# A change to a kernel

A Trainium2 kernel in raw Bass. Each change is traced through the code before it is run; then its result is given, and at the end why.

## The inputs

From the reference program:

~~~python
kernel_name = 'mk_hybrid_d2_jaxref_r8_12bae8'
~~~

The reference program's inputs, by name, type and shape:

~~~text
L0_attn_a_x: float32 [2, 512, 512]
L0_attn_a_w_q: float32 [512, 512]
L0_attn_a_w_k: float32 [512, 512]
L0_attn_a_w_v: float32 [512, 512]
L0_attn_a_w_o: float32 [512, 512]
L0_attn_b_W_in: float32 [2048, 512]
L0_attn_b_conv_w: float32 [1024, 4]
L0_attn_b_conv_b: float32 [1024]
L0_attn_b_W_x: float32 [64, 1024]
L0_attn_b_W_dt: float32 [1024, 32]
L0_attn_b_b_dt: float32 [1024]
L0_attn_b_A_log: float32 [1024, 16]
L0_attn_b_D: float32 [1024]
L0_attn_b_W_out: float32 [512, 1024]
L0_ffn_w_gate: float32 [1376, 512]
L0_ffn_b_gate: float32 [1376]
L0_ffn_w_up: float32 [1376, 512]
L0_ffn_b_up: float32 [1376]
L0_ffn_w_down: float32 [512, 1376]
L0_ffn_b_down: float32 [512]
L1_attn_a_wq: float32 [4096, 512]
L1_attn_a_wk: float32 [1024, 512]
L1_attn_a_wv: float32 [1024, 512]
L1_attn_a_wo: float32 [512, 4096]
L1_attn_b_w_gate: float32 [1376, 512]
L1_attn_b_w_up: float32 [1376, 512]
L1_attn_b_w_down: float32 [512, 1376]
L1_ffn_route_w: float32 [8, 512]
L1_ffn_A: float32 [8, 16, 512]
L1_ffn_Bw: float32 [8, 512, 16]
~~~

## The kernel

This version passes the check below. Parts that the changes do not touch are left out, as marked.

~~~python
from contextlib import ExitStack
import numpy as np
import concourse.bass as bass
from concourse import mybir
F32 = mybir.dt.float32
F32R = mybir.dt.float32r
I32 = mybir.dt.int32
BF16 = mybir.dt.bfloat16
ALU = mybir.AluOpType
ACT = mybir.ActivationFunctionType
AX = mybir.AxisListType
P = 128
B, L, H = 2, 512, 512
TT, HC = L // P, H // P
INTER = 1376
FK = -(-INTER // P)
D_IN, N_ST, R_DT, K_CONV = 1024, 16, 32, 4
DT = D_IN // P
A_HEADS, A_DK = 32, 16
G_KV, G_REP, G_HD = 8, 4, 128
GH = G_KV * G_REP
# ... lines 22 to 28 stand in the diff
TOPK = INTER // 2
TK_W = [512, 512, INTER - 1024]
LN_EPS, RMS_EPS = 1e-5, 1e-6
RING, RING_IN = 8, 4
HL = L // 2
QS = 8
NG = 4
SEG = HL + 1
G_RING = 3
def unit_names():
# ... lines 39 to 43 left out
    names += [(w, h) for h in range(G_KV * G_REP) for w in ("gq", "go")]
# ... lines 45 to 82 left out
def item_units(item):
    kind = item[0]
    if kind == "attn_qkv":
        return [("aq", m) for m in range(HC)] + [("ak", m) for m in range(HC)] + [("av", c) for c in range(HC)]
    if kind == "attn_out":
        return [("ao", c) for c in range(HC)]
    if kind == "fproj":
        return [("fg", item[2]), ("fu", item[2])]
    if kind == "fdown":
        return [("fd", item[2])]
    if kind == "mproj":
        return [("mx", i) for i in range(DT)]
    if kind == "mback":
        i = item[2]
        return ([("mg", i)] if i < DT else []) + ([("mo", i - 1)] if i else [])
    if kind == "gqa":
        out = [("gv", i) for i in range(2 * HC)] + [("gk", 0), ("gq", 0), ("gq", 1)]
        for h in range(GH):
            if h + 2 < GH:
                out.append(("gq", h + 2))
            if (h + 3) % G_REP == 0 and h + 3 < GH:
                out.append(("gk", (h + 3) // G_REP))
            if h % G_REP == 0 and h:
                out += [("go", h - G_REP + r) for r in range(G_REP)]
        return out + [("go", GH - G_REP + r) for r in range(G_REP)]
# ... lines 108 to 128 stand in the diff
        out[name] = (at, at + w)
        at += w
    return out, at
CONST, CONST_W = columns([("ident", P), ("mask", P), ("key_scale", P), ("cos", L), ("sin", L), ("rev", E)])
SMALL, SMALL_W = columns([("b_gate", FK), ("b_up", FK), ("conv_w", DT * K_CONV), ("conv_b", DT), ("b_dt", DT), ("D", DT),
                          ("A_log", DT * N_ST), ("W_x", DT * 64), ("W_dt", D_IN), ("route_A", HC * (E * R_LORA + E)), ("Bw", H)])
# ... lines 135 to 142 stand in the diff
g_v g_v_kept g_k g_q g_swap g_cos g_rot g_roped g_q_high g_k_split g_q_split g_scores g_shift g_exp g_p g_turned g_pT_act g_pT_dve
g_values g_hi g_lo g_out
l_h l_read l_wh l_turned l_kept l_out
k_bits k_cand k_count k_mask k_gate k_up k_silu k_up_kept k_abs k_masked k_turned k_hi k_lo k_acc
# ... lines 147 to 157 left out
def hybrid_layers(nc, x_d, units_d, const_d, small_d, bdown_d, out_d):
# ... lines 159 to 166 left out
    with ExitStack() as ctx:
# ... lines 168 to 171 left out
        stack_in = [s["a_stack_in_0"], s["a_stack_in_1"], s["a_stack_in_2"]]
        x_in = [s["x_in_0"], s["x_in_1"]]
        bc_in = [s["m_bc_in_0"], s["m_bc_in_1"]]
        max_in = [s["a_max_in_0"], s["a_max_in_1"]]
        stack_out = [s["a_stack_out_0"], s["a_stack_out_1"]]
# ... lines 177 to 185 left out
        x = sb("x_sb", [P, B, TT, H])
        hT_hi = sb("hT_hi", [P, B, HC, L], F32R)
        hT_lo = sb("hT_lo", [P, B, HC, L], F32R)
# ... lines 189 to 201 left out
        def cut(stage, words, parts=1, dt=F32):
            at = cuts.get(stage, 0)
            cuts[stage] = at + words
            base, size = areas["rows" if stage in ("n", "l", "m_rows") else "stages"]
            assert cuts[stage] <= size, (stage, cuts[stage])
# ... lines 207 to 223 stand in the diff
        m_bc = cut("m", 2 * N_ST * HL, 2 * N_ST)
        m_e, m_l, m_dt = cut("m_rows", 2 * HL, 2), cut("m_rows", 2 * HL, 2), cut("m_rows", 4 * HL, 4)
        m_v, m_dtx = cut("m", 2 * HL, 2), cut("m", 2 * HL, 2)
        m_dA, m_st = cut("m", 2 * NG * SEG, 2 * NG), cut("m", G_RING * NG * SEG, G_RING * NG)
# ... lines 228 to 237 left out
        g_k_hi, g_k_lo = f_hi, f_lo
        g_q_hi, g_q_lo = cut("g", 1024, 2, F32R), cut("g", 1024, 2, F32R)
        g_s0 = cut("g", P)
        g_pr = cut("g", TT * (TT + 1) // 2 * P)
# ... lines 242 to 248 stand in the diff
        k_s, k_u, k_abs = cut("k", TT * INTER, TT), cut("k", TT * INTER, TT), cut("k", TT * INTER, TT)
        k_eq = cut("k", INTER)
        k_junk = cut("k", INTER, 2, BF16)
        k_sign = k_eq[:, :].bitcast(BF16)
# ... lines 253 to 258 left out
        l_whT = cut("l", L)
        l_eq, l_rank, l_hot = cut("l", TT * E, TT), cut("l", TT * E, TT), cut("l", TT * E, TT)
        l_max, l_first = cut("l", TT), cut("l", TT)
        ps = ctx.enter_context(nc.psum_tensor("ps", [P, 8, 512], F32))
        def col(name, lo=0, hi=None):
            a, b = (CONST if name in CONST else SMALL)[name]
            t = const if name in CONST else small
            return t[:, a + lo:(a + hi if hi is not None else b)]
# ... lines 267 to 273 stand in the diff
            def did(ins, sem=None):
                sem = step if sem is None else sem
                ins.then_inc(sem, 1)
                made[sem.name] = made.get(sem.name, 0) + 1
                eng.wait_ge(sem, made[sem.name])
            def go(ins, sem=None):
                sem = step if sem is None else sem
                ins.then_inc(sem, 1)
                made[sem.name] = made.get(sem.name, 0) + 1
            def own(sem, back):
                if made.get(sem.name, 0) > back:
                    eng.wait_ge(sem, made[sem.name] - back)
            def need(sem, k=1):
                seen[sem.name] = seen.get(sem.name, 0) + k
                eng.wait_ge(sem, seen[sem.name])
            def reuse(name, sem, depth=1, step=1):
                uses[name] = uses.get(name, 0) + 1
                if uses[name] > depth:
                    eng.wait_ge(sem, step * (uses[name] - depth))
# ... lines 293 to 298 left out
            return dict(did=did, go=go, own=own, need=need, reuse=reuse, f_reuse=f_reuse, skip_f=skip_f)
        block = ctx.enter_context(nc.Block())
        @block.sync
        def _(sp):
            c = counting(sp)
            sp.dma_start(x[:, 0], x_d[0].rearrange("(t p) h -> p t h", p=P)).then_inc(x_in[0], 16)
            sp.dma_start(const[:, :], const_d).then_inc(s["const_in"], 16)
            at = {"u": 0, "bc": 0}
            def load_units(upto):
                while at["u"] < min(upto, len(order)):
                    u = at["u"]
                    if u >= RING_IN:
                        sp.wait_ge(s["unit_split"], u - RING_IN + 1)
                    sp.dma_start(w_in[:, u % RING_IN], units_d[UNIT_AT[order[u]]]).then_inc(unit_in[u % RING_IN], 16)
                    at["u"] += 1
            def load_bc(b, half, q):
                for r in (q * QS, q * QS + 4, N_ST + q * QS, N_ST + q * QS + 4):
                    sp.dma_start(m_bc[:, r:r + 4], bc_d[b, r:r + 4, half * HL:(half + 1) * HL].partition_broadcast(P))\
                        .then_inc(bc_in[q], 16)
            load_units(RING_IN)
            sp.dma_start(x[:, 1], x_d[1].rearrange("(t p) h -> p t h", p=P)).then_inc(x_in[1], 16)
            sp.dma_start(small[:, :], small_d).then_inc(s["small_in"], 16)
            sp.dma_start(bdown[:, :], bdown_d.partition_broadcast(P)).then_inc(s["bdown_in"], 16)
            for n, it in enumerate(items):
                nxt = first_unit[n] + len(item_units(it))
                b = it[1]
                if it[0] == "attn_qkv":
                    load_units(first_unit[n] + 2 * HC)
                    for qk in range(2):
                        for m in range(HC):
                            if qk:
# ... lines 330 to 358 stand in the diff
                    sp.wait_ge(s["m_bc_out"], 16 * (b + 1))
                    load_bc(b, 0, 0)
                    load_bc(b, 0, 1)
                elif it[0] == "scan" and it[2:] in ((0, DT - 1, 1), (1, 0, 0)):
                    load_units(first_unit[n] + RING_IN)
                    left = it[4] * QS // NG
                    sp.wait_ge(s["m_u"], (2 * b + 1) * DT * N_ST // NG - left)
                    sp.wait_ge(s["m_hc"], (2 * b + 1) * DT * N_ST // NG - left)
# ... lines 367 to 370 left out
            for b in range(B):
                sp.wait_ge(s["x_added"], row_done[b])
                sp.dma_start(out_d[b].rearrange("(t p) h -> p t h", p=P), x[:, b]).then_inc(s["x_out"], 16)
            sp.wait_ge(s["x_out"], 16 * B)
        @block.gpsimd
        def _(pool):
            c = counting(pool)
            need = c["need"]
            at, ropes = {"u": 0}, {"all": 0, "q": 0}
            pool.wait_ge(s["const_in"], 16)
            def split_units(upto):
                while at["u"] < min(upto, len(order)):
                    u = at["u"]
# ... lines 384 to 387 left out
                    c["did"](nc.gpsimd.tensor_scalar(w_hi[:, r], raw, 1.0, 1.0, ALU.mult, ALU.mult), s["unit_hi"])
                    c["did"](nc.gpsimd.tensor_tensor(w_lo[:, r], raw, w_hi[:, r].bitcast(F32), ALU.subtract), s["unit_split"])
                    at["u"] += 1
            for n, it in enumerate(items):
                if it[0] == "topk":
                    split_units(first_unit[n] + 2 * len(TK_W) * HC)
                    for t in range(TT):
                        need(s["k_mask"])
                        c["did"](nc.gpsimd.tensor_tensor(k_s[:, t], k_u[:, t], k_abs[:, t], ALU.mult), s["k_masked"])
                    split_units(first_unit[n] + len(item_units(it)))
                elif it[0] == "gqa":
                    names = item_units(it)
                    for k, name in enumerate(names):
                        if name[0] not in ("gk", "gq"):
                            continue
# ... lines 403 to 405 left out
                        c["did"](nc.gpsimd.tensor_tensor(sw, sw, col("sin"), ALU.mult), s["g_rot"])
                        ropes["all"] += 1
                        if name[0] == "gq":
                            need(s["g_q_high"])
                            r = ropes["q"] % 2
                            c["did"](nc.gpsimd.tensor_tensor(g_q_lo[:, r], g_qk[:, r], g_q_hi[:, r].bitcast(F32), ALU.subtract), s["g_q_split"])
# ... lines 412 to 414 left out
                    split_units(first_unit[n] + len(item_units(it)))
        @block.tensor
        def _(pe):
            c = counting(pe)
# ... lines 419 to 425 stand in the diff
                drains[sem.name] = drains.get(sem.name, 0) + 1
                drained[bank] = (sem, drains[sem.name])
                return ps[:, bank]
            def mm(out, lhsT, rhs, start, stop, sem=None):
                ins = T.matmul(out, lhsT, rhs, start=start, stop=stop)
                if sem is not None:
                    ins.then_inc(sem, 1)
                elif at["owed"]:
                    ins.then_inc(s["unit_used"], at["owed"])
                    at["owed"] = 0
            def mm3(out, lhi, llo, rhi, rlo, start, stop, sem=None):
                mm(out, llo, rhi, start, False)
                mm(out, lhi, rlo, False, False)
                mm(out, lhi, rhi, False, stop, sem)
            def turn(out, in_, sem=None):
                ins = T.transpose(out, in_, ident)
                if sem is not None:
                    ins.then_inc(sem, 1)
            def unit(name, ahead=0):
                u = at["u"] + ahead
# ... lines 446 to 448 left out
            def release(k=1):
                at["u"] += k
                at["owed"] += k
            def project(bank_ap, name, b, sem):
                hi, lo = unit(name)
                for k in range(HC):
                    w = slice(k * P, (k + 1) * P)
# ... lines 456 to 458 left out
            def rows(bank_ap, names, src_hi, src_lo, t, width, sem):
                for k in range(HC):
                    hi, lo = unit(names[k], k)
                    w = slice(t * P, (t + 1) * P)
                    mm3(bank_ap[:, 0:width], src_hi[:, k, w], src_lo[:, k, w], hi[:, 0:width], lo[:, 0:width],
                        k == 0, k == HC - 1, sem if k == HC - 1 else None)
            def turn_tiles(src, turned, drain):
                for k in range(HC):
                    o = claim(k, drain)
                    for t in range(TT):
                        turn(o[:, t * P:(t + 1) * P], src[:, t, k * P:(k + 1) * P], turned if t == TT - 1 else None)
# ... lines 470 to 473 left out
            def attn_qkv(b):
                for w in ("aq", "ak"):
                    for m in range(HC):
                        project(claim(4 + m % 2, s["a_lo"]), (w, m), b, s["a_proj"])
                for t in range(TT):
                    rows(claim(t, s["a_v_kept"]), [("av", k) for k in range(HC)], hT_hi[:, b], hT_lo[:, b], t, H, s["a_v"])
                release(HC)
# ... lines 481 to 528 stand in the diff
                need(s["o_lo"], HC)
                for t in range(TT):
                    rows(claim(4 + t % 2, s["x_added"]), [("ao", k) for k in range(HC)], a_oT_hi, a_oT_lo, t, H, s["a_out"])
                release(HC)
            def down(name, k, last, split, acc, kp=P):
                need(split)
                hi, lo = unit(name)
                for t in range(TT):
                    if k == 0:
                        claim(t, s["x_added"])
                    w = slice(t * P, (t + 1) * P)
# ... lines 540 to 542 left out
            def fproj(b, k):
                project(claim(4, s["f_gated"]), ("fg", k), b, s["f_gate"])
                project(claim(5, s["f_mul"]), ("fu", k), b, s["f_up"])
            def fdown(b, k):
                down(("fd", k), k, FK - 1, s["f_split"], s["f_acc"])
            def mproj(b):
                for i in range(DT):
                    project(claim(4 + i % 2, s["m_pad"]), ("mx", i), b, s["m_proj"])
            def mssm(b):
                need(s["m_silu"], DT)
                claim(6, s["m_ssm_kept"])
                for t in range(TT):
                    for i in range(DT):
                        mm(ps[:, 6, t * 64:(t + 1) * 64], m_xs[:, i, t * P:(t + 1) * P], col("W_x", i * 64, (i + 1) * 64),
                           i == 0, i == DT - 1, s["m_ssm"] if (t, i) == (TT - 1, DT - 1) else None)
            def mturn(b):
                need(s["m_rows"])
                o = claim(7, s["m_rows_kept"])
                for t in range(TT):
                    turn(o[0:64, t * P:(t + 1) * P], m_ssm[:, t], s["m_turned"] if t == TT - 1 else None)
            def scan_first(b):
                need(s["m_rows_kept"])
            def scan(b, half, i, q):
                def time_steps(i):
                    o = claim(6, s["m_dt_clip"])
                    for r in range(2):
                        mm(o[:, r * HL:(r + 1) * HL], col("W_dt", (i + r) * P, (i + r + 1) * P)[0:R_DT],
# ... lines 570 to 574 left out
                if q == 0:
                    if i % 2 and i + 1 < DT:
                        time_steps(i + 1)
                    claim(7, s["m_y_kept"])
                for g in range(q * QS // NG, (q + 1) * QS // NG):
                    need(s["m_hc"])
                    slot = scan_group(b, half, i, g) % G_RING * NG
                    for r in range(NG):
                        st = g * NG + r
                        mm(ps[:, 7, 0:HL], ident, m_st[:, slot + r, 1:SEG], st == 0, st == N_ST - 1, s["m_y"] if r == NG - 1 else None)
            def mback(b, i):
                if i < DT:
                    project(claim(4 + i % 2, s["f_gated"]), ("mg", i), b, s["f_gate"])
# ... lines 588 to 590 left out
            def gqa(b):
                for half in range(2):
                    for t in range(TT):
                        rows(claim(t, s["g_v_kept"]), [("gv", half * HC + k) for k in range(HC)], hT_hi[:, b], hT_lo[:, b], t, 512, s["g_v"])
                    release(HC)
                def claim_rope(bank):
                    o = claim(bank, s["g_swap"])
                    drains["g_swap"] += 1
                    drained[bank] = (s["g_swap"], drains["g_swap"])
# ... lines 600 to 604 left out
                def scores(h):
# ... lines 606 to 610 left out
                    for t in range(TT):
                        bank, at_s = g_bank[t]
# ... lines 613 to 666 left out
            def lora(b):
                for t in range(TT):
                    o = claim(4 + t // 2, s["l_read"]) if t % 2 == 0 else ps[:, 4 + t // 2]
                    a, w = t % 2 * EW, slice(t * P, (t + 1) * P)
# ... lines 671 to 674 left out
                o = claim(6, s["l_kept"])
                for t in range(TT):
                    turn(o[:, t * P:(t + 1) * P], l_wh[:, t], s["l_turned"] if t == TT - 1 else None)
                need(s["l_kept"])
                for t in range(TT):
                    mm(claim(t, s["x_added"]), l_whT[:, t * P:(t + 1) * P], col("Bw"), True, True, s["l_out"])
            def topk(b):
                for j, w in enumerate(TK_W):
                    for kind, sem, drain, bank in (("tg", s["k_gate"], s["k_silu"], 0), ("tu", s["k_up"], s["k_up_kept"], 4)):
                        for t in range(TT):
                            rows(claim(bank + t, drain), [(kind, j, k) for k in range(HC)], hT_hi[:, b], hT_lo[:, b], t, w, sem)
                        release(HC)
                need(s["k_masked"], TT)
                for k in range(FK + 1):
                    if k < FK:
                        kp = min(P, INTER - k * P)
                        o = claim(4 + k % 2, s["k_lo"])
                        for t in range(TT):
                            turn(o[0:kp, t * P:(t + 1) * P], k_s[:, t, k * P:k * P + kp], s["k_turned"] if t == TT - 1 else None)
# ... lines 694 to 705 left out
        def _(act):
            c = counting(act, s["act_step"])
            did, go, need, reuse = c["did"], c["go"], c["need"], c["reuse"]
            A = nc.scalar.activation
            heads_done = {"g": 0, "swap": 0, "counts": 0}
            def ln(b):
                need(s["ln_stat"])
                did(A(sd[:, :], mv[:, :, 1], ACT.Sqrt, bias=eps[:, 0:1]), s["ln_sqrt"])
                for k in range(HC):
                    need(s["ln_turned"])
                    did(A(hT_hi[:, b, k], ps[:, k], ACT.Copy), s["ln_hi"])
# ... lines 717 to 743 stand in the diff
                    did(A(a_oT_hi[:, k], ps[:, k], ACT.Copy), s["o_hi"])
            def fmul(b, k):
                need(s["f_gate"])
                reuse("f_g", s["f_mul"])
                did(A(f_g[:, :], ps[:, 4], ACT.Silu, bias=col("b_gate", k, k + 1)), s["f_gated"])
            def mproj(b):
                need(s["m_pad_zero"])
                for i in range(DT + 1):
                    if i < DT:
                        need(s["m_proj"])
                        reuse("m_pad", s["m_conv"], 2)
                        did(A(m_pad[:, i % 2, K_CONV - 1:K_CONV - 1 + L], ps[:, 4 + i % 2], ACT.Copy), s["m_pad"])
                    if i:
                        need(s["m_conv"])
                        did(A(m_xs[:, i - 1], m_acc[:, (i - 1) % 2], ACT.Silu), s["m_silu"])
            def mssm(b):
                need(s["m_rms_in"])
                did(A(m_rms, m_rms, ACT.Sqrt, bias=eps[:, 1:2]), s["m_rms_sqrt"])
            def mturn(b):
                need(s["m_turned"])
                did(A(m_ssmT[0:64, :], ps[0:64, 7], ACT.Copy), s["m_rows_kept"])
            def scan(b, half, i, q):
                def time_steps(i):
                    need(s["m_dt_pre"])
                    reuse("m_e", s["m_dt_sub"])
                    for r in range(2):
                        did(A(m_e[:, r], ps[:, 6, r * HL:(r + 1) * HL], ACT.Abs, bias=col("b_dt", i + r, i + r + 1)))
                    did(A(m_e, m_e, ACT.Exp, scale=-1.0), s["m_dt_exp"])
                    did(A(m_l, m_e, ACT.Ln, bias=1.0), s["m_dt_ln"])
# ... lines 773 to 776 left out
                for g in range(q * QS // NG, (q + 1) * QS // NG):
# ... lines 778 to 780 left out
                    for r in range(NG):
                        st = i * N_ST + g * NG + r
                        go(A(m_dA[:, n % 2 * NG + r, 1:SEG], m_dt[:, i % 4], ACT.Exp, scale=negA[:, st:st + 1]), s["m_dA"])
                if q == 0 and i % 2 and i + 1 < DT:
                    time_steps(i + 1)
            def mback(b, i):
                if i < DT:
                    need(s["f_gate"])
                    reuse("f_g", s["f_mul"])
                    did(A(f_g[:, :], ps[:, 4 + i % 2], ACT.Silu), s["f_gated"])
            def gqa(b):
                for half in range(2):
                    for t in range(TT):
                        need(s["g_v"])
                        did(A(g_v[:, t, half * 512:(half + 1) * 512], ps[:, t], ACT.Copy), s["g_v_kept"])
                def swap(bank):
                    need(s["g_cos"])
                    reuse("g_sw", s["g_roped"], 2)
                    sw = g_sw[:, heads_done["swap"] % 2]
                    heads_done["swap"] += 1
                    did(A(sw[0:64, :], ps[64:128, bank], ACT.Copy), s["g_swap"])
                    did(A(sw[64:128, :], ps[0:64, bank], ACT.Copy), s["g_swap"])
                def exp(t):
                    bank, at_s = g_bank[t]
# ... lines 805 to 808 left out
                    did(A(g_p[t], g_s0 if t == 0 else ps[:, bank, at_s:at_s + (t + 1) * P], ACT.Exp, bias=g_sh[:, t:t + 1],
                          scale=G_HD ** -0.5, accum_out=g_sum[:, t:t + 1]), s["g_exp"])
# ... lines 811 to 846 left out
            def topk(b):
                lo = 0
                for w in TK_W:
                    for t in range(TT):
                        need(s["k_gate"])
                        did(A(k_s[:, t, lo:lo + w], ps[:, t, 0:w], ACT.Silu), s["k_silu"])
                        did(A(k_abs[:, t, lo:lo + w], k_s[:, t, lo:lo + w], ACT.Abs), s["k_abs"])
                    lo += w
                first = heads_done["counts"]
                def one_bit(counts, cands):
                    act.wait_ge(s["k_cand"], cands + 1)
                    for r in range(2):
                        A(k_sign[:, r * INTER:(r + 1) * INTER], k_abs[:, 2 + r], ACT.Sign, bias=k_cand.bitcast(F32)[:, 2 + r:3 + r], scale=-1.0,
# ... lines 860 to 866 left out
                for k in range(FK):
# ... lines 868 to 870 left out
                    did(A(f_hi[0:kp, k % 2], ps[0:kp, 4 + k % 2], ACT.Copy), s["k_hi"])
# ... lines 872 to 874 left out
            for n, it in enumerate(items):
                if n == 1:
                    act.wait_ge(s["small_in"], 16)
                    did(A(negA[:, :], col("A_log"), ACT.Exp), s["negA_exp"])
# ... lines 879 to 884 left out
        def _(dve):
            c = counting(dve, s["dve_step"])
            did, go, need, reuse = c["did"], c["go"], c["need"], c["reuse"]
            V = nc.vector
            done = {"g": 0, "bits": 0, "cands": 0, "swap": 0}
            own, held = c["own"], []
            def split(hi, lo, src, sem):
                did(V.tensor_copy(hi, src))
                did(V.tensor_tensor(lo, src, hi.bitcast(F32), ALU.subtract), sem)
            def add_rows(b, t, bank):
                go(V.tensor_tensor(x[:, b, t], x[:, b, t], ps[:, bank], ALU.add), s["x_added"])
            def ln(b):
                own(s["x_added"], 0)
                for t in range(TT):
                    go(V.bn_stats(stat[:, t], x[:, b, t]))
                own(s["dve_step"], 0)
                for t in range(TT - 1):
                    go(V.bn_aggr(mv[:, t], stat[:, t]))
                did(V.bn_aggr(mv[:, TT - 1], stat[:, TT - 1]), s["ln_stat"])
                need(s["ln_sqrt"])
                did(V.reciprocal(sd[:, :], sd[:, :]))
                for t in range(TT):
                    go(V.tensor_scalar(xn[:, t], x[:, b, t], mv[:, t, 0:1], sd[:, t:t + 1], ALU.subtract, ALU.mult), s["ln_rows"])
                for k in range(HC):
                    need(s["ln_hi"])
                    go(V.tensor_tensor(hT_lo[:, b, k], ps[:, k], hT_hi[:, b, k].bitcast(F32), ALU.subtract), s["ln_lo"])
            def attn_qkv(b):
# ... lines 912 to 953 stand in the diff
                    did(V.tensor_tensor(a_oT_lo[:, k], ps[:, k], a_oT_hi[:, k].bitcast(F32), ALU.subtract), s["o_lo"])
                for t in range(TT):
                    need(s["a_out"])
                    add_rows(b, t, 4 + t % 2)
# ... lines 958 to 961 left out
            def fmul(b, k):
# ... lines 963 to 967 left out
                did(V.scalar_tensor_tensor(f_s[:, :], ps[:, 5], col("b_up", k, k + 1), f_g[:, :], ALU.add, ALU.mult), s["f_mul"])
# ... lines 969 to 973 left out
            def mproj(b):
                did(V.memset(m_pad[:, :, 0:K_CONV - 1], 0.0), s["m_pad_zero"])
                for i in range(DT):
# ... lines 977 to 981 left out
                    did(V.tensor_scalar(acc, m_pad[:, i % 2, 0:L], w[0], col("conv_b", i, i + 1), ALU.mult, ALU.add))
                    for j in range(1, K_CONV):
                        did(V.scalar_tensor_tensor(acc, m_pad[:, i % 2, j:j + L], w[j], acc, ALU.mult, ALU.add),
                            s["m_conv"] if j == K_CONV - 1 else None)
            def mssm(b):
                need(s["m_ssm"])
                did(V.tensor_copy(m_ssm, ps[:, 6, 0:TT * 64].rearrange("p (t f) -> p t f", t=TT)), s["m_ssm_kept"])
                did(V.tensor_tensor(m_sq, m_ssm, m_ssm, ALU.mult))
                parts = ((0, R_DT), (R_DT, R_DT + N_ST), (R_DT + N_ST, R_DT + 2 * N_ST))
                for k, (lo, hi) in enumerate(parts):
                    ms = m_rms[:, k * TT:(k + 1) * TT]
                    did(V.reduce_sum(ms, m_sq[:, :, lo:hi], AX.X))
                    did(V.tensor_scalar(ms, ms, 1.0 / (hi - lo), None, ALU.mult), s["m_rms_in"] if k == 2 else None)
                need(s["m_rms_sqrt"])
                did(V.reciprocal(m_rms, m_rms))
                for k, (lo, hi) in enumerate(parts):
                    did(V.tensor_tensor(m_ssm[:, :, lo:hi], m_ssm[:, :, lo:hi], across(m_rms[:, k * TT:(k + 1) * TT], hi - lo),
                                        ALU.mult), s["m_rows"] if k == 2 else None)
            def scan(b, half, i, q):
                tokens = slice(half * HL, (half + 1) * HL)
                def time_steps_1(i):
                    need(s["m_dt_exp"])
                    for r in range(2):
                        go(V.tensor_scalar(m_dt[:, i % 4 + r], ps[:, 6, r * HL:(r + 1) * HL], col("b_dt", i + r, i + r + 1), 0.0,
                                           ALU.add, ALU.max), s["m_dt_clip"] if r else None)
                    did(V.tensor_scalar(m_v, m_e, 1.0, 1.0, ALU.add, ALU.subtract))
                    did(V.tensor_tensor(m_v, m_v, m_e, ALU.subtract))
                def time_steps_2(i):
                    dt = m_dt[:, i % 4:i % 4 + 2]
                    need(s["m_dt_ln"])
                    did(V.tensor_tensor(m_v, m_l, m_v, ALU.subtract), s["m_dt_sub"])
                    did(V.tensor_tensor(dt, dt, m_v, ALU.add))
                    did(V.tensor_tensor(m_dtx, dt, m_xs[:, i:i + 2, tokens], ALU.mult), s["m_dtx"])
# ... lines 1015 to 1019 left out
                def inputs(half, i, g):
                    n = scan_group(b, half, i, g)
                    slot = n % G_RING * NG
# ... lines 1023 to 1026 left out
                    if half:
                        at = i * N_ST + g * NG
# ... lines 1029 to 1031 left out
                def following(g):
                    at = (half * DT + i) * (N_ST // NG) + g + 1
# ... lines 1034 to 1041 left out
                for g in range(q * QS // NG, (q + 1) * QS // NG):
                    n = scan_group(b, half, i, g)
                    slot, dA = n % G_RING * NG, n % 2 * NG
# ... lines 1045 to 1061 left out
                    if half == 0:
                        at = i * N_ST + g * NG
# ... lines 1064 to 1079 left out
            def gqa(b):
                def times_cos(out, bank, sem):
# ... lines 1082 to 1099 left out
                def top(t, src=None):
                    bank, at_s = g_bank[t]
                    return V.reduce_max(g_max[:, t:t + 1], ps[:, bank, at_s:at_s + (t + 1) * P] if src is None else src, AX.X)
                def shifts(t):
                    pair = slice(t, t + 2)
# ... lines 1105 to 1181 left out
            def topk(b):
# ... lines 1183 to 1195 left out
                def one_bit(j, cands, steps, counts):
# ... lines 1197 to 1202 left out
                    V.tensor_scalar(k_ok[:, 0:2], k_cnt[:, 0:2], TOPK - 0.5, -1.0, ALU.is_lt, ALU.mult).then_inc(s["k_bits"], 1)
                    dve.wait_ge(s["k_count"], counts + 2)
                    V.tensor_scalar(k_ok[:, 2:4], k_sum, 2.0 * TOPK - INTER - 0.5, -1.0, ALU.is_lt, ALU.mult).then_inc(s["k_bits"], 1)
# ... lines 1206 to 1265 left out
def unit_block(name, w):
    def out_tile(m, rows):
        part = np.zeros((P, H), np.float32)
        part[:rows.shape[0]] = rows
        return part.T.reshape(HC, P, P).transpose(1, 0, 2).reshape(P, HC * P)
    def in_rows(cols):
        part = np.zeros((P, 512), np.float32)
        part[:cols.shape[1], :cols.shape[0]] = cols.T
        return part
    kind, k = name[0], name[1]
    r = slice(k * P, (k + 1) * P)
    if kind in ("aq", "ak", "fg", "fu", "mx", "gq", "gk"):
# ... lines 1278 to 1282 left out
    if kind in ("av", "ao", "fd", "mo", "go", "td"):
# ... lines 1284 to 1346 left out
~~~

## The check

Each version is built for the chip and then run in the instruction-level simulator with its race detector on. The run must end, and the outputs must be finite and agree with the reference within bounds. A version can fail by a data race, a semaphore race, a deadlock, NaN or inf, wrong values, a read of memory that it has not written, or a refusal by the build. The simulator fills memory that was never written with NaN and refuses most reads of bytes that still belong to an earlier tile.

## Change 1, to the kernel above

~~~diff
--- before.py
+++ after.py
@@ -22,7 +22,9 @@
 SYS, IMG = 35, 107
 E, R_LORA = 8, 16
 EW = E * R_LORA + E
-A_LEAD = 3
+A_QUADS = A_HEADS // 4
+A_ROWS = 3 * A_DK
+A_LAG = 6
 A_VW = 32
 BITS = 5
 ARENA = 19300
@@ -108,21 +110,8 @@
     if kind == "topk":
         return [(w, j, c) for j in range(len(TK_W)) for w in ("tg", "tu") for c in range(HC)] + [("td", k) for k in range(FK)]
     return []
-def attention_banks():
-    banks, n = {}, 0
-    for g in range(-A_LEAD, A_HEADS):
-        for r in range(TT):
-            if g + A_LEAD < A_HEADS:
-                banks[g + A_LEAD, r] = n % 2
-                n += 1
-            if r == 1 and turns_maxima(g):
-                banks["maxima", (g + 1) // 2] = n % 2
-                n += 1
-    return banks
 def scan_group(b, half, i, g):
     return ((2 * b + half) * DT + i) * (N_ST // NG) + g
-def turns_maxima(g):
-    return g % 2 == 1 and 0 <= (g + 1) // 2 < A_HEADS // 2
 def columns(widths):
     at, out = 0, {}
     for name, w in widths:
@@ -135,8 +124,8 @@
 SEMS = """const_in small_in bdown_in x_in_0 x_in_1 x_out unit_in_0 unit_in_1 unit_in_2 unit_in_3
 unit_hi unit_split unit_used consts_ready eps_set negA_exp dve_step act_step x_added
 ln_stat ln_sqrt ln_rows ln_turned ln_hi ln_lo
-a_proj a_hi a_lo a_stack_out_0 a_stack_out_1 a_stack_in_0 a_stack_in_1 a_stack_in_2 a_v a_v_kept a_ones
-a_scores a_max a_max_split a_max_turned a_max_rows a_max_in_0 a_max_in_1 a_scores_T a_exp a_values a_quad_kept a_quad_turned a_normed o_turned o_hi o_lo a_out
+a_proj a_hi a_lo a_stack_out_0 a_stack_out_1 a_stack_in_0 a_stack_in_1 a_stack_in_2 a_v a_v_kept a_ones a_kept_ones
+a_scores a_max a_max_split a_max_turned a_max_rows a_max_in_0 a_max_in_1 a_ones_in a_scores_T a_exp a_values a_quad_kept a_quad_turned a_normed o_turned o_hi o_lo a_out
 f_gate f_up f_gated f_mul f_split f_acc
 m_proj m_pad_zero m_pad m_conv m_silu m_ssm m_ssm_kept m_rms_in m_rms_sqrt m_rows m_turned m_rows_kept m_bc_out m_bc_in_0 m_bc_in_1
 m_dt_pre m_dt_exp m_dt_ln m_dt_clip m_dt_sub m_dtx m_dA m_u m_h m_hc m_y m_y_kept
@@ -207,17 +196,17 @@
             t = nc.alloc_sbuf_tensor_at(f"{stage}_{at}", [P, words * 4 // mybir.dt.size(dt)], dt, offset=base + 4 * at, align_bytes=4)
             return t[:, :] if parts == 1 else t[:, :].rearrange("p (a c) -> p a c", a=parts)
         xn = cut("n", TT * H, TT)
-        a_hi, a_lo = cut("a", 1024, 2, F32R), cut("a", 1024, 2, F32R)
         a_v = cut("a", TT * A_HEADS * A_VW, TT)
         a_q, a_k = cut("a", 3 * 1024, 6, F32R), cut("a", 3 * 1024, 6, F32R)
+        a_hi, a_lo = a_q[:, 4:6], a_k[:, 4:6]
         a_o = cut("a", TT * H, TT)
-        a_max = cut("a", 16, 2)
-        a_max_hl = cut("a", 32, 2, F32R)
+        a_max = cut("a", 32, 2)
+        a_max_hl = cut("a", 64, 2, F32R)
         a_max_T = cut("a", 2 * P, 2)
         a_inv = cut("a", 16)
         a_quad = cut("a", L)
         cuts["a_out"] = cuts["a"]
-        a_pT = cut("a", 2 * TT * L, 2)
+        a_pT = cut("a", 8 * L, 8)
         a_oT_hi, a_oT_lo = cut("a_out", HC * L, HC, F32R), cut("a_out", HC * L, HC, F32R)
         m_xs = cut("m", DT * L, DT)
         cuts["m_front"] = cuts["m"]
@@ -242,7 +231,6 @@
         g_p = [g_pr[:, t * (t + 1) // 2 * P:(t + 1) * (t + 2) // 2 * P] for t in range(TT)]
         g_bank = [(0, 0), (0, P), (1, 0), (2, 0)]
         g_out_bank = [6, 3, 7, 3]
-        a_bank = attention_banks()
         g_pT = cut("g", TT * L, TT)
         g_a_hi, g_a_lo = cut("g", G_REP * L, G_REP, F32R), cut("g", G_REP * L, G_REP, F32R)
         g_max, g_sh, g_sum, g_inv = cut("g", TT), cut("g", TT), cut("g", TT), cut("g", TT)
@@ -267,7 +255,7 @@
         def across(ap, n):
             return ap.unsqueeze(ap.ndim).broadcast_to(list(ap.shape) + [n])
         ident = col("ident")
-        stack_d = nc.dram_tensor("stack_scratch", (B, 2, 4, A_HEADS, A_DK, L), F32, kind="Internal").ap()
+        stack_d = nc.dram_tensor("stack_scratch", (B, 2, 3, A_HEADS, A_DK, L), F32, kind="Internal").ap()
         bc_d = nc.dram_tensor("bc_scratch", (B, 2 * N_ST, L), F32, kind="Internal").ap()
         def counting(eng, step=None):
             made, seen, uses = {}, {}, {}
@@ -330,29 +318,35 @@
                                 load_units(first_unit[n] + 2 * HC + m + 1)
                             for part, sem, src in ((0, s["a_hi"], a_hi), (1, s["a_lo"], a_lo)):
                                 c["need"](sem)
-                                for r in range(2):
-                                    slot = 2 * part + r if qk == 0 else 2 * r + part
+                                for slot in (((0, 1), (2,)), ((0, 2), (1,)))[qk][part]:
                                     sp.dma_start(stack_d[b, qk, slot, 8 * m:8 * m + 8].rearrange("h r t -> (h r) t"), src[:, m % 2].bitcast(F32))\
                                         .then_inc(stack_out[m % 2], 16)
                     load_units(nxt)
                 elif it[0] == "attn_heads":
                     for r in range(2):
-                        sp.wait_ge(stack_out[r], 4 * 16 * HC * (b + 1))
-                    def load_pair(j):
+                        sp.wait_ge(stack_out[r], 3 * 16 * HC * (b + 1))
+                    def load_quad(j):
                         if j > 2:
-                            sp.wait_ge(s["a_scores_T"], 2 * A_HEADS * b + 4 * (j - 2))
+                            sp.wait_ge(s["a_scores_T"], 4 * A_HEADS * b + 16 * (j - 2))
                         for qk, dst in ((0, a_q), (1, a_k)):
-                            for h in range(2):
-                                sp.dma_start(dst[0:64, j % 3 * 2 + h].bitcast(F32), stack_d[b, qk, :, 2 * j + h])\
+                            for h in range(4):
+                                row = h % 2 * 64
+                                sp.dma_start(dst[row:row + A_ROWS, j % 3 * 2 + h // 2].bitcast(F32), stack_d[b, qk, :, 4 * j + h])\
                                     .then_inc(stack_in[j % 3], 16)
-                    for j in range(3):
-                        load_pair(j)
-                    for j in range(A_HEADS // 2):
+                    load_quad(0)
+                    c["need"](s["a_ones"])
+                    for row in (A_ROWS, 64 + A_ROWS):
+                        sp.dma_start(a_k[row:row + 2].bitcast(F32), a_quad[0:2].unsqueeze(1).broadcast_to([2, 6, L])).then_inc(s["a_ones_in"], 16)
+                    load_quad(1)
+                    load_quad(2)
+                    for j in range(A_QUADS):
                         c["need"](s["a_max_rows"])
-                        sp.dma_start(a_q[64:66, j % 3 * 2:j % 3 * 2 + 2].rearrange("p s t -> p (s t)").bitcast(F32), a_max_T[0:16, j % 2])\
-                            .then_inc(max_in[j % 2], 16)
-                        if 1 <= j and j + 2 < A_HEADS // 2:
-                            load_pair(j + 2)
+                        for h in range(2):
+                            row = h * 64 + A_ROWS
+                            sp.dma_start(a_q[row:row + 2, j % 3 * 2:j % 3 * 2 + 2].rearrange("p s t -> p (s t)").bitcast(F32),
+                                         a_max_T[16 * h:16 * h + 16, j % 2]).then_inc(max_in[j % 2], 16)
+                        if 1 <= j and j + 2 < A_QUADS:
+                            load_quad(j + 2)
                 elif it[0] == "mturn":
                     c["need"](s["m_rows_kept"])
                     sp.dma_start(bc_d[b], m_ssmT[R_DT:R_DT + 2 * N_ST, :]).then_inc(s["m_bc_out"], 16)
@@ -419,7 +413,7 @@
             need = c["need"]
             T = nc.tensor
             drains, drained = {}, {}
-            at = {"u": 0, "owed": 0, "stacks": [0, 0, 0], "maxima": [0, 0]}
+            at = {"u": 0, "owed": 0, "stacks": [0, 0, 0], "maxima": [0, 0], "ones": 0}
             def claim(bank, sem):
                 if bank in drained:
                     pe.wait_ge(*drained[bank])
@@ -481,48 +475,57 @@
                 need(s["a_v_kept"], TT)
             def attn_heads(b):
                 if b == 0:
-                    need(s["a_ones"], 2 * TT + 1)
-                for g in range(-A_LEAD, A_HEADS + 2):
-                    for r in range(TT):
-                        n = g + A_LEAD
-                        w = slice(r * P, (r + 1) * P)
-                        if n < A_HEADS:
-                            slot = n % 6
-                            if n % 2 == 0 and r == 0:
-                                at["stacks"][n // 2 % 3] += 64
-                                pe.wait_ge(stack_in[n // 2 % 3], at["stacks"][n // 2 % 3])
-                            mm(claim(a_bank[n, r], s["a_max"]), a_q[0:64, slot, w], a_k[0:64, slot], True, True, s["a_scores"])
-                        if r == 1 and turns_maxima(g):
-                            j = (g + 1) // 2
-                            need(s["a_max_split"])
-                            turn(claim(a_bank["maxima", j], s["a_max_rows"])[0:16, 0:P], a_max_hl[:, j % 2].bitcast(F32), s["a_max_turned"])
-                        if 0 <= g < A_HEADS:
-                            if g % 2 == 0 and r == 0:
-                                at["maxima"][g // 2 % 2] += 16
-                                pe.wait_ge(max_in[g // 2 % 2], at["maxima"][g // 2 % 2])
-                            bank = 2 + r // 2 * 2
-                            if r % 2 == 0:
-                                if bank + 1 in drained:
-                                    pe.wait_ge(*drained[bank + 1])
-                                claim(bank, s["a_exp"])
-                                drained[bank + 1] = drained[bank]
-                            mm(ps[:, bank + r % 2], a_k[0:66, g % 6, w], a_q[0:66, g % 6], True, True, s["a_scores_T"] if r % 2 else None)
-                        if 0 < g <= A_HEADS:
-                            head = g - 1
-                            bank, rows_at = 6 + head // 4 % 2, head % 4 * A_VW
-                            if r % 2 == 0:
-                                need(s["a_exp"])
-                            if (head % 4, r) == (0, 0):
-                                claim(bank, s["a_quad_kept"])
-                            ins = T.matmul(ps[rows_at:rows_at + A_VW, bank], a_v[:, r, head * A_VW:(head + 1) * A_VW],
-                                           a_pT[:, head % 2, r * L:(r + 1) * L], start=r == 0, stop=r == TT - 1,
-                                           tile_position=(0, rows_at))
-                            if r == TT - 1:
-                                ins.then_inc(s["a_values"], 1)
-                        if g % 4 == 1 and g > 4 and r == 2:
-                            o = claim(6 + (g - 5) // 4 % 2, s["a_normed"])
-                            for t in range(TT):
-                                turn(o[:, t * P:(t + 1) * P], a_quad[:, t * P:(t + 1) * P], s["a_quad_turned"] if t == TT - 1 else None)
+                    need(s["a_kept_ones"], 2 * TT)
+                def maxima(k):
+                    j, bank = k // TT - 1, 6 + (k // TT - 1) % 2
+                    if k % TT == 0 and 0 <= j < A_QUADS:
+                        need(s["a_max_split"])
+                        turn(claim(bank, s["a_max_rows"])[0:32, 0:P], a_max_hl[:, j % 2].bitcast(F32), s["a_max_turned"])
+                for k in range(TT * A_QUADS + A_LAG + 3):
+                    j, r = k // TT, k % TT
+                    w = slice(r * P, (r + 1) * P)
+                    if j < A_QUADS:
+                        if r == 0:
+                            at["stacks"][j % 3] += 8 * 16
+                            pe.wait_ge(stack_in[j % 3], at["stacks"][j % 3])
+                        for pair in range(2):
+                            slot, bank = j % 3 * 2 + pair, pair * 2
+                            claim(bank, s["a_max"])
+                            for h in range(2):
+                                rows_in = slice(64 * h, 64 * h + A_ROWS)
+                                mm(ps[:, bank + h], a_q[rows_in, slot, w], a_k[rows_in, slot], True, True, s["a_scores"] if h else None)
+                    kT = k - A_LAG
+                    j, r = kT // TT, kT % TT
+                    w = slice(r * P, (r + 1) * P)
+                    for pair in range(2):
+                        if 0 <= kT < TT * A_QUADS:
+                            if kT == 0 and pair == 0:
+                                at["ones"] += 32
+                                pe.wait_ge(s["a_ones_in"], at["ones"])
+                            if r == 0 and pair == 0:
+                                at["maxima"][j % 2] += 32
+                                pe.wait_ge(max_in[j % 2], at["maxima"][j % 2])
+                            slot = j % 3 * 2 + pair
+                            for h in range(2):
+                                rows_in = slice(64 * h, 64 * h + A_ROWS + 2)
+                                mm(claim(4 + h, s["a_exp"]), a_k[rows_in, slot, w], a_q[rows_in, slot], True, True, s["a_scores_T"])
+                        if pair == 0:
+                            maxima(k)
+                    kV = k - A_LAG - 1
+                    j, r = kV // TT, kV % TT
+                    if 0 <= kV < TT * A_QUADS:
+                        need(s["a_exp"], 4)
+                        if r == 0:
+                            claim(6 + j % 2, s["a_quad_kept"])
+                        for h in range(4):
+                            ins = T.matmul(ps[h * A_VW:(h + 1) * A_VW, 6 + j % 2], a_v[:, r, (4 * j + h) * A_VW:(4 * j + h + 1) * A_VW],
+                                           a_pT[:, kV % 2 * 4 + h], start=r == 0, stop=r == TT - 1, tile_position=(0, h * A_VW))
+                        ins.then_inc(s["a_values"], 1)
+                    kQ = k - A_LAG - 5
+                    if kQ >= 0 and kQ % TT == 0:
+                        o = claim(6 + kQ // TT % 2, s["a_normed"])
+                        for t in range(TT):
+                            turn(o[:, t * P:(t + 1) * P], a_quad[:, t * P:(t + 1) * P], s["a_quad_turned"] if t == TT - 1 else None)
             def attn_out(b):
                 need(s["a_normed"], A_HEADS // 4)
                 turn_tiles(a_o, s["o_turned"], s["o_lo"])
@@ -717,27 +720,36 @@
             def attn_qkv(b):
                 for m in range(2 * HC):
                     need(s["a_proj"])
-                    reuse(f"a_hi{m % 2}", stack_out[m % 2], 1, 4 * 16)
+                    reuse(f"a_hi{m % 2}", stack_out[m % 2], 1, 3 * 16)
                     did(A(a_hi[:, m % 2], ps[:, 4 + m % 2], ACT.Copy), s["a_hi"])
                 for t in range(TT):
                     need(s["a_v"])
                     did(A(a_v[:, t].rearrange("p (h d) -> p h d", h=A_HEADS)[:, :, 0:A_DK], ps[:, t].rearrange("p (h d) -> p h d", h=A_HEADS), ACT.Copy),
                         s["a_v_kept"])
             def attn_heads(b):
-                for g in range(-A_LEAD, A_HEADS):
-                    if turns_maxima(g):
-                        j = (g + 1) // 2
+                def maxima(k):
+                    j, bank = k // TT - 1, 6 + (k // TT - 1) % 2
+                    if k % TT == 0 and 0 <= j < A_QUADS:
                         need(s["a_max_turned"])
-                        reuse(f"max_in{j % 2}", max_in[j % 2], 1, 16)
-                        did(A(a_max_T[0:16, j % 2], ps[0:16, a_bank["maxima", j], 0:P], ACT.Copy), s["a_max_rows"])
-                    if g < 0:
-                        continue
-                    for r in range(2):
-                        need(s["a_scores_T"])
-                        if g > 1 or b:
-                            act.wait_ge(s["a_values"], A_HEADS * b + max(g - 1, 0))
-                        did(A(a_pT[:, g % 2, r * 1024:(r + 1) * 1024], ps[:, 2 + 2 * r:4 + 2 * r].rearrange("p a c -> p (a c)"), ACT.Exp,
-                              scale=A_DK ** -0.5), s["a_exp"])
+                        reuse(f"max_in{j % 2}", max_in[j % 2], 1, 2 * 16)
+                        go(A(a_max_T[0:32, j % 2], ps[0:32, bank, 0:P], ACT.Copy), s["a_max_rows"])
+                for k in range(TT * A_QUADS + A_LAG + 3):
+                    kQ = k - A_LAG - 5
+                    if kQ >= 0 and kQ % TT == 0:
+                        quad = kQ // TT
+                        act.wait_ge(s["a_values"], TT * (A_QUADS * b + quad + 1))
+                        reuse("a_quad", s["a_quad_turned"])
+                        go(A(a_quad, ps[:, 6 + quad % 2], ACT.Copy), s["a_quad_kept"])
+                    kT = k - A_LAG
+                    for pair in range(2):
+                        if 0 <= kT < TT * A_QUADS:
+                            if kT > 1 or b:
+                                act.wait_ge(s["a_values"], TT * A_QUADS * b + max(kT - 1, 0))
+                            for h in range(2):
+                                need(s["a_scores_T"])
+                                go(A(a_pT[:, kT % 2 * 4 + pair * 2 + h], ps[:, 4 + h], ACT.Exp, scale=A_DK ** -0.5), s["a_exp"])
+                        if pair == 0:
+                            maxima(k)
             def attn_out(b):
                 for k in range(HC):
                     need(s["o_turned"])
@@ -912,42 +924,39 @@
                 if b == 0:
                     heads = a_v.rearrange("p t (h d) -> p t h d", h=A_HEADS)
                     for t in range(TT):
-                        did(V.memset(heads[:, t, :, A_DK:A_DK + 1], 1.0), s["a_ones"])
-                        did(V.memset(heads[:, t, :, A_DK + 1:A_VW], 0.0), s["a_ones"])
+                        go(V.memset(heads[:, t, :, A_DK:A_DK + 1], 1.0), s["a_kept_ones"])
+                        go(V.memset(heads[:, t, :, A_DK + 1:A_VW], 0.0), s["a_kept_ones"])
                 for m in range(2 * HC):
                     need(s["a_hi"])
-                    reuse(f"a_lo{m % 2}", stack_out[m % 2], 1, 4 * 16)
+                    reuse(f"a_lo{m % 2}", stack_out[m % 2], 1, 3 * 16)
                     did(V.tensor_tensor(a_lo[:, m % 2], ps[:, 4 + m % 2], a_hi[:, m % 2].bitcast(F32), ALU.subtract), s["a_lo"])
+            def norm(quad):
+                need(s["a_quad_turned"])
+                o = ps[:, 6 + quad % 2].rearrange("p (t h d) -> p t h d", t=TT, h=4)
+                did(V.reciprocal(a_inv.rearrange("p (t h) -> p t h", t=TT), o[:, :, :, A_DK]))
+                did(V.tensor_tensor(a_o[:, :, 64 * quad:64 * quad + 64].rearrange("p t (h d) -> p t h d", h=4), o[:, :, :, 0:A_DK],
+                                    across(a_inv.rearrange("p (t h) -> p t h", t=TT), A_DK), ALU.mult), s["a_normed"])
             def attn_heads(b):
-                if b == 0:
-                    did(V.memset(a_k[64:66, :, :].bitcast(F32), 1.0), s["a_ones"])
-                for g in range(-A_LEAD, A_HEADS + 3):
-                    n = g + A_LEAD
-                    for r in range(TT):
-                        if n < A_HEADS:
+                go(V.memset(a_quad, 1.0), s["a_ones"])
+                for k in range(TT * A_QUADS + A_LAG + 3):
+                    kN = k - A_LAG - 6
+                    if kN >= 0 and kN % TT == 0:
+                        norm(kN // TT)
+                    j, r = k // TT, k % TT
+                    if j < A_QUADS:
+                        if r == 0:
+                            own(s["a_max_split"], 1)
+                        for pair in range(2):
                             need(s["a_scores"])
-                            if n % 2 == 0 and r == 0:
-                                own(s["a_max_split"], 0)
-                            k = n % 2 * TT + r
-                            go(V.reduce_max(a_max[:, n // 2 % 2, k:k + 1], ps[:, a_bank[n, r]], AX.X), s["a_max"])
-                        if r == 0 and g > 4 and g % 4 == 1:
-                            quad = (g - 5) // 4
-                            dve.wait_ge(s["a_values"], A_HEADS * b + g - 1)
-                            reuse("a_quad", s["a_quad_turned"])
-                            did(V.tensor_copy(a_quad, ps[:, 6 + quad % 2]), s["a_quad_kept"])
-                        if r == 0 and g > 4 and g % 4 == 2:
-                            quad = (g - 6) // 4
-                            need(s["a_quad_turned"])
-                            o = ps[:, 6 + quad % 2].rearrange("p (t h d) -> p t h d", t=TT, h=4)
-                            did(V.reciprocal(a_inv.rearrange("p (t h) -> p t h", t=TT), o[:, :, :, A_DK]))
-                            did(V.tensor_tensor(a_o[:, :, 64 * quad:64 * quad + 64].rearrange("p t (h d) -> p t h d", h=4), o[:, :, :, 0:A_DK],
-                                                across(a_inv.rearrange("p (t h) -> p t h", t=TT), A_DK), ALU.mult), s["a_normed"])
-                    if n < A_HEADS and n % 2 == 1:
-                        top, hl = a_max[:, n // 2 % 2], a_max_hl[:, n // 2 % 2]
-                        own(s["a_max"], 0)
-                        reuse("a_max_hl", s["a_max_turned"], 2)
-                        did(V.tensor_scalar(hl[:, 0:8], top, -1.0, None, ALU.mult))
-                        did(V.scalar_tensor_tensor(hl[:, 8:16], top, -1.0, hl[:, 0:8].bitcast(F32), ALU.mult, ALU.subtract), s["a_max_split"])
+                            top = a_max[:, j % 2].rearrange("p (h c) -> p h c", h=2)[:, :, pair * TT + r]
+                            go(V.reduce_max(top, ps[:, pair * 2:pair * 2 + 2], AX.X), s["a_max"])
+                        if r == TT - 1:
+                            top = a_max[:, j % 2].rearrange("p (h c) -> p h c", h=2)
+                            hl = a_max_hl[:, j % 2].rearrange("p (h l c) -> p h l c", h=2, l=2)
+                            own(s["a_max"], 0)
+                            reuse("a_max_hl", s["a_max_turned"], 2)
+                            did(V.tensor_scalar(hl[:, :, 0], top, -1.0, None, ALU.mult))
+                            go(V.scalar_tensor_tensor(hl[:, :, 1], top, -1.0, hl[:, :, 0].bitcast(F32), ALU.mult, ALU.subtract), s["a_max_split"])
             def attn_out(b):
                 for k in range(HC):
                     need(s["o_hi"])
~~~

### Trace

1. The hunks in order.
- Constants: `A_LEAD` goes; `A_QUADS`=8, `A_ROWS`=48, `A_LAG`=6 arrive; `attention_banks` and `turns_maxima` go.
- SEMS gains `a_kept_ones` and `a_ones_in`.
- Cuts: `a_hi`/`a_lo` become `a_q[:, 4:6]`/`a_k[:, 4:6]`; `a_max` 32 words, `a_max_hl` 64, `a_pT` 8*L.
- `stack_d` has 3 slots.
- Sync: 3 stack writes per m, `load_quad`, ones by DMA, two max DMAs per quad.
- PE, ACT and DVE `attn_heads` are rewritten over k; the `a_quad` copy moves from DVE to ACT.

2. Space. Old words: a_hi and a_lo 2048, `a_max` 16, `a_max_hl` 32, `a_pT` 4096. New: 0, 32, 64, 4096. The total falls by 2000 words, so the area still holds it. `a_oT_hi` at the `a_out` cut overlays `a_pT` as before.

3. Stack contents. For qk=0, hi goes to slots 0,1 and lo to 2: (hi,hi,lo). For qk=1, hi goes to 0,2 and lo to 1: (hi,lo,hi). The products are hi·hi + hi·lo + lo·hi, over 48 rows. Per m there are 3 DMAs on `stack_out[m%2]`; over 2·HC=8 trips, each parity gets 4 trips, 12 DMAs, 192 = 3*16*HC. The wait `3 * 16 * HC * (b + 1)` matches. `reuse(..., 1, 3*16)` waits for all earlier trips on that parity.

4. Does `a_hi` in `a_q[:, 4:6]` collide with ring slot 2? In the sync stream the `stack_out` waits precede every `load_quad`, so stack reads finish before slots 4,5 are loaded. For b=1, ACT writes `a_hi` after `a_proj`, which PE issues after finishing b=0 heads in program order; intervening layers also need `a_normed`. The last reader of slots 4,5 is PE for quad 5 (5%3=2), long done, and observed through a PE semaphore since PE completes in order. DVE `a_lo` follows ACT's `a_hi`. Closed for WAR against PE. Quads 6,7 use slots 0..3. The max DMA into slots 4,5 for quad 5 was awaited by PE.

5. Do ones rows survive? `a_lo` writes all 128 partitions of `a_k[:, 4:6]`, rows 48:50 and 112:114 included, so ones must be rewritten for each b. DVE does `go(V.memset(a_quad, 1.0), s["a_ones"])` per b; sync does `c["need"](s["a_ones"])`, then two DMAs into `a_k[row:row+2]`, all six slots, after the `stack_out` waits. PE waits 32 more at kT==0. `load_quad` writes rows 0:48 and 64:112 only: disjoint from 48:50 and 112:114. Source `a_quad[0:2]` [2,512] unsqueezed to [2,6,512]; destination [2,6,512]. The zero step is in this source's middle dim, not its partition dim, and is allowed. The a_k rows at b=1 are rewritten after the last PE reads of b=0, by the same chain as step 4.

6. Is `a_quad` overwritten by ACT while the ones DMA still reads it? ACT's first copy needs `a_values` of quad 0, which PE issues after `a_ones_in` at kT==0. Ordered. At b=1, the memset follows PE's reads of `a_quad` from b=0: DVE `norm(7)` waited `a_quad_turned`. The area is also shared with other stages: `cuts["a_out"]`, m, g. DVE's earlier work and the attn_qkv needs come between. ACT's copy of b=0 is behind that turned semaphore as well. Closed.

7. `load_quad` geometry. `dst[row:row+48, slot]` is [48,512]; the source `stack_d[b, qk, :, 4j+h]` is [3,16,512]. The shapes differ in rank. The old form had destination [64,512] against [4,16,512], so an equal-element copy with a differing shape is exactly what already built; the new one has the same ranks. `stack_in[j%3]` gets 8 DMAs =128 per quad; PE adds 8*16. Matches. Can counts mix? Quads j and j+3 share a semaphore; load j+3 waits `a_scores_T`, which comes after PE's wait for j. At b=1 the semaphore starts from a settled total.

8. `load_quad(j)` for j>2 waits `a_scores_T >= 4*32*b + 16*(j-2)`: per kT, two pairs × two heads = 4; per quad 16; per b 128. For j=3: 16, quad 0's transposed scores done. The first-pass reads of quad 0 come earlier in PE order. Good.

9. Maxima. DVE `a_scores` is incremented once per pair by the second matmul (`h` true). `a_max` view (h c): 16 columns per h? `a_max` 32 words in 2 parts is 16 each; h=2 gives c=8; column pair*4+r. Output `top` [P,2] strided; input `ps[:, 2pair:2pair+2]` [P,2,512], reduced over X to [P,2]. `a_max_hl` 64 words/2=32 each: (h l c) = 2·2·8. hl[:, :, 0] is [P,2,8], matching top. Turned gives rows h*16 + l*8 + c. Sync takes `a_max_T[16h:16h+16, j%2]`, 16 rows × 128 = l, pair, r, t: 2×1024. Destination `a_q[row:row+2, 2 slots]` as [2, 1024]: partition l, then slot=pair, r, t. Correct. Head 4j+h': row = h'%2, slot h'//2 — pair=h'//2, h=h'%2. PE agrees.

10. Sign and layout: scores_T = lhsT `a_k` [50, w] against `a_q` [50,512], giving [key, query] plus ones·(−max). The old code did the same with 66 rows. Max is over all keys for each query. PE first-pass: out[query w, key]. Good. Operands start at partitions 0 or 64, heights 48/50; row groups 0,1 and 2,3. Two row tiles target different banks (2pair, 2pair+1; 4 and 5), so the TensorE collision rule is satisfied.

11. Bank claims. `claim(bank, s["a_max"])` claims bank 0 or 2 covering bank+1 as well. Within this stage the next claim of bank 0 waits for the `a_max` which read both. But banks 1 and 3 are also used by attn_qkv, which drains them through `a_v_kept` (banks 0..3). Does PE wait? `need(s["a_v_kept"], TT)` at the end of attn_qkv, shown just before `attn_heads`, closes attn_qkv's use of banks 1 and 3. Within attn_heads the `drained` records of 1 and 3 are not renewed; `turn_tiles` in attn_out claims banks 1 and 3 with only a stale record. Bank 3's last `a_max` is at k=31; attn_out begins with `need(s["a_normed"], 8)`, by DVE after its maxima. Closed. Count semantics: claim increments `drains["a_max"]` once per pair, and DVE makes one `a_max` per pair. Consistent.

12. Banks 4,5: `claim(4+h, a_exp)` per score, four per kT; ACT does four exps in the same order. The n-th claim's drain is a_exp n. First claim waits the attn_qkv `a_lo`. Then ACT `need(a_scores_T)` once per matmul. Good.

13. Banks 6,7: quad j's values go to 6+j%2; maxima j at bank 6+j%2 at k=4(j+1). Values of quad j start at kV=4j, k=4j+7. Maxima j at k=4j+4. Then the value claim waits maxima's drain `a_max_rows`. Quad j's values finish at k=4j+10; its turn at kQ=4j, k=4j+11; normed. Maxima j+2 at k=4j+12, same bank, claims after `a_normed` j. Within k=4j+11: claim of turn waits `a_quad_kept` j. Ordering alternates consistently: maxima, values, quad turn. At k=4j+11 also quad j+1's values start (bank other). Accumulation groups in one bank: four heads on separate quadrants, with `start` at r==0 clearing only its quadrant; the bank holds no other group between. Maxima writes 32 partitions at k=4j+4, before. Good.

14. Deadlock check at k=4j+11, with k=4j+12. DVE: `norm` at kN=4j, k=4j+12, placed before the scores at k=4j+12. PE at k=4j+12: its scores claim banks 0,2 waiting `a_max` from k=4j+11; DVE has done those. Then maxima(k=4j+12) waits `a_normed` j, which DVE does at its k=4j+12 start, needing `a_quad_turned`, issued at PE k=4j+11. That needs ACT's `a_quad_kept` at ACT k=4j+11, which needs a_values TT*(j+1), from PE's k=4j+10. ACT ahead of that must finish exps of k=4j+10: PE issued them. Maxima turn j+2 is drained by ACT maxima(k) in pair 0 after two exps, and PE places it after pair 0's scores. ACT's wait `max(kT-1,0)` needs kV=kT-2, issued at k-1. Fine. Last k: loop 41 trips, k≤40; last kQ=28 needs k=39; kN=28 needs k=40. Good.

15. Max DMA versus PE: j's maxima at k=4j+4, use at k=4j+6. `load_quad(j+2)` on sync sits behind `a_max_rows` j and waits `a_scores_T` 16·j, quad j-1, finished at PE k=4j+5 — after maxima j; PE needs quad j+2 at k=4j+8. No cycle. Does the max DMA for j overwrite `a_q` rows of j-3? `load_quad(j)` waited on it. Rows 48:50 were never read by the score pass, which uses 0:48.

16. `a_max_T` reuse: `reuse(max_in, 1, 32)`; two DMAs per quad; PE adds 32. DVE `own(a_max_split, 1)` at quad j waits split j-2, protecting `a_max` parity; `a_max_hl` reuse depth 2. The `go` copies by ACT: `a_pT` reads follow `need(a_exp, 4)`. `a_o` and `a_inv` use `did`. `a_kept_ones` 2*TT is awaited by PE for b==0; `a_v` columns 16:32 are disjoint from ACT's. They persist to b=1 unless other stages overlay, as already for the old memsets only at b==0.

17. GpSimd splits and cross stage use: `a_q`'s new offset starts after `a_v`, whose own start moves to the former `a_hi` place. `a_v` is written by ones at b==0 only; the area "stages" is shared with m, g, k cuts. If an item that writes the m, g or k cuts over `a_v` ran between b=0 and b=1 attention, the ones would be lost, yet that held for the old offset too, and the item order is left out. ACT's `a_hi` write at the next b is after a different layer's reads only if order gives it; those lines are also left out.

18. Forecast. The riskiest new access is ACT's overwrite of `a_quad` after the ones DMA, closed by PE's `pe.wait_ge(s["a_ones_in"], at["ones"])` before values; next the bank pair claim, closed within the stage by the shared `a_max`. No fault survives, so the change is expected to pass.

Verdict before the run: it passes the check (chance of passing: 73 in 100).

### Result

The version passed the check. It also gave the right result on a Trainium2 chip.

## Why change 1 passed

A near version deadlocked:

~~~text
DeadlockException: Deadlock detected!
simulate(): machine quiescent with 15 timeline(s) still parked — deadlock:
  Core 0: SP waits for ACT, ACT waits for PE, PE waits for SP.
  The program has branches, so an instruction said to be still to come may never run.
  Core 0: SP is stuck at I-218 (DMACopy, kernel.py:346): a_max_rows (Sem141) is 1 and must be >= 2. ACT I
~~~

From that version to this one:

~~~diff
--- before.py
+++ after.py
@@ -500,5 +500,5 @@
                     for pair in range(2):
                         if 0 <= kT < TT * A_QUADS:
-                            if kT == 0:
+                            if kT == 0 and pair == 0:
                                 at["ones"] += 32
                                 pe.wait_ge(s["a_ones_in"], at["ones"])
~~~

The easiest place to break is the count on `a_ones_in`. For each `b` SP issues two DMAs, for rows `A_ROWS` and `64 + A_ROWS`, each adding 16: 32 in all. PE's wait sits inside `for pair in range(2):`, so `if kT == 0 and pair == 0:` lets `at["ones"] += 32` run once per `b`: targets 32, then 64, which match the DMAs.

The near version had `if kT == 0:`. It ran the block for both pairs, so at `b` = 0 the second wait asked for 64 while only 32 could arrive. PE therefore stops at k = 6 (kT = 0, pair 1). Quad 0's maxima, turned at k = 4, are already done; quad 1's turn is due at k = 8 and is never issued. ACT thus makes one `a_max_rows`, and SP parks in `c["need"](s["a_max_rows"])` for j = 1: "`a_max_rows` (Sem141) is 1 and must be >= 2". The message's ring, SP on ACT, ACT on PE, PE on SP, fits this. The part of the message shown names no `a_ones_in` value; PE's exact wait follows from the one differing line, since the version without the second wait passed.

The deciding rule comes from the code: a wait's target must not exceed the increments that can be issued before it.

The trace in hindsight. Step 5 decided it: two DMAs for the ones rows against "PE waits 32 more at kT==0". Recounted, 2 × 16 = 32 per `b`, which agrees. The step leaves out `and pair == 0`, the part that keeps the wait to one per `b`, and step 14's deadlock check does not return to it. Step 17 rested on left-out lines (the item order); step 7 closed the shape question on code that already built. The result settles both for this run: the build accepted the DMA shapes, and no lost ones or overlay fault showed, on the simulator and on the chip.

To carry over. When a wait with a running target is moved into an inner loop, count how many times its guard lets it run and compare the summed target with the increments the other queue issues.
